# A change to a kernel

A Trainium2 kernel in raw Bass. Each change is traced through the code before it is run; then its result is given, and at the end why.

## The kernel

This version passes the check below. Parts that the changes do not touch are left out, as marked.

~~~python
import concourse.bass as bass
from concourse import mybir
from contextlib import ExitStack
import numpy as np
class Counter:
    def __init__(self, handle, unit=1):
        self.handle, self.unit, self.value = handle, unit, 0
    def give(self):
        self.value += self.unit
        return self, self.value
class Queue:
    def __init__(self, counter):
        self.steps, self.counter = [], counter
    def do(self, make, *marks, counter=None, quiet=False):
        mark = None if quiet else (counter or self.counter).give()
        self.steps.append((make, marks, mark))
        return mark
    def emit(self, engine):
        reached = {}
        for make, marks, mark in self.steps:
# ... lines 21 to 25 left out
            if mark is not None:
                instruction.then_inc(mark[0].handle, mark[0].unit)
def recurrent_gated_moe(nc: bass.Bass, x, w13t, w2t, router_wt, router_b, gate_wt, gate_b_row, state_wt, input_wt,
                        state_b, input_b, rec_at, out_wt, out_b_row, ln_w, ln_b, out, x_parts_dram, y_dram, ys_dram):
    f32, f16, bf16, i32, u32 = (mybir.dt.float32, mybir.dt.float16, mybir.dt.bfloat16, mybir.dt.int32,
                                mybir.dt.uint32)
    ALU, ACT, AX = mybir.AluOpType, mybir.ActivationFunctionType, mybir.AxisListType
    P = 128
    T, D = x.shape
    KD = D // P
    NT = T // P
    E = router_wt.shape[2]
    N = rec_at.shape[0]
    F = w2t.shape[0]
    TOPK = 4
    ROUTE_SCALE = 2.5
    EPS = 1e-5
    BT = 4
    NB = NT // BT
    BW = BT * P
    G = P // N
# ... lines 47 to 49 left out
    XS, WS = 16.0, 64.0
    DESCALE = 1.0 / (XS * WS)
    NBLK = T * TOPK // P + E
# ... lines 53 to 58 stand in the diff
        def sb(name, shape, dt=f32):
            return ctx.enter_context(nc.sbuf_tensor(name, shape, dt))
        def sem(name, unit=1):
            return Counter(ctx.enter_context(nc.semaphore(name)), unit)
        x_sb = sb("x_sb", [P, NT, D])
# ... lines 64 to 77 stand in the diff
        newton = sb("newton", [P, 2, NT])
        rstd2 = sb("rstd2", [P, 2, NT])
# ... lines 80 to 82 left out
        before_h = sb("before_h", [P, P], f16)
        ones_h = sb("ones_h", [P, P], f16)
# ... lines 85 to 88 left out
        lnb_sb = sb("lnb_sb", [P, KD])
        router_f = sb("router_f", [P, KD, E])
        router_p = sb("router_p", [P, 2, KD, E], f16)
        router_bias = sb("router_bias", [P, E])
# ... lines 93 to 95 left out
        state_bias = sb("state_bias", [P, 1])
        rec_bd = sb("rec_bd", [P, P])
        bias_rows = sb("bias_rows", [3, 2, D], bf16)
# ... lines 99 to 106 left out
        token_of = sb("token_of", [P, NBLK], u32)
        row_of = sb("row_of", [P, NBLK], u32)
# ... lines 109 to 117 stand in the diff
            at[0] += width
# ... lines 119 to 147 stand in the diff
        nblk_f = scratch_of(1)
# ... lines 149 to 163 stand in the diff
        sh_y = xn_f[:, :, :].rearrange("p (s b) d -> p s b d", s=2)
        PW = 2 * 2 * D
# ... lines 166 to 170 left out
        XG_RING, YS_RING = 6, 4
# ... lines 172 to 178 left out
        FIN_RING = 8
        fin_ring = w_all[:, :, :].rearrange("p e w -> p (e w)")[:, 0:FIN_RING * 2 * (TOPK + 1) * D].bitcast(f32)\
            .rearrange("p (r k d) -> p r k d", r=FIN_RING, k=TOPK + 1)
        bank = [ctx.enter_context(nc.psum_tensor(f"bank{i}", [P, 512], f32)) for i in range(8)]
        s_pe, s_act, s_dve, s_pool = sem("pe_done"), sem("act_done"), sem("dve_done"), sem("pool_done")
        pe, act, dve, pool, sync = Queue(s_pe), Queue(s_act), Queue(s_dve), Queue(s_pool), Queue(None)
        def load(dst, src, name, *marks, queue=None):
            return (queue or sync).do(lambda e: e.dma_start(dst, src), *marks, counter=sem(name, 16))
        XL = 4
        x_view = x.rearrange("(n p) d -> p n d", p=P)
        x_in = [load(x_sb[:, n:n + XL, :], x_view[:, n:n + XL, :], f"x_in{n}") for n in range(0, NT, XL)]
        router_in = load(router_f[:, :, :], router_wt, "router_in", queue=act)
# ... lines 191 to 203 stand in the diff
        z = [pool.do(lambda e, t=t: e.memset(t, 0.0)) for t in
             (ident_h[:, :], ident_f[:, :], shift_f[:, :], rec_bd[:, :], state_pad[:, :, :, :])]
# ... lines 206 to 209 left out
        ones_ready = [pool.do(lambda e, t=t: e.memset(t, 1.0)) for t in
                      (ones_col[:, :], ones_row3[:, :], ones_h[:, :], before_h[:, :], tri_h[:, :, :])]
        before_ready = pool.do(lambda e: e.affine_select(out=before_h[:, :], in_=before_h[:, :], compare_op=ALU.is_gt,
                                                         fill=0.0, base=0, pattern=[[1, P]], channel_multiplier=-1),
                               ones_ready[3])
        for j, cmp in enumerate((ALU.is_ge, ALU.is_gt)):
            tri_ready = pool.do(lambda e, j=j, cmp=cmp: e.affine_select(
# ... lines 217 to 228 stand in the diff
                             counter=s_bd)
# ... lines 230 to 265 stand in the diff
            rstd_ready.append(dve.do(lambda e: e.tensor_tensor(rstd2[:, :, r], rstd2[:, :, r], newton[:, :, r], ALU.mult), y))
        TP = [bank[0], bank[1]]
        tp = {"n": 0, "free": [(), ()]}
        def transposed(src_of, dst, ready, engine, *extra):
# ... lines 270 to 274 left out
            view = tb.rearrange("p (k t) -> p k t", k=KD) if len(dst.shape) == 3 else tb
            copy = (lambda e: e.activation(dst, view, ACT.Copy)) if engine is act else (lambda e: e.tensor_copy(dst, view))
# ... lines 277 to 326 stand in the diff
        ysh_view = ys_dram.rearrange("(n p) d -> p n d", p=P)
        def shared_up(b):
            for half, bk in ((0, SG), (1, SU)):
                steps = [(k, px, pw) for k in range(KD) for px, pw in SPLIT3]
                for j, (k, px, pw) in enumerate(steps):
                    m = pe.do(lambda e, half=half, bk=bk, j=j, k=k, px=px, pw=pw:
                              e.matmul(bk[:, :], w_shared[:, pw * WG + (2 * k + half) * F:pw * WG + (2 * k + half + 1) * F],
# ... lines 334 to 340 stand in the diff
            shared["h"] = (hh, pool.do(lambda e: e.tensor_tensor(sh_parts[:, 1, :], sh_h, sh_parts[:, 0, :], ALU.subtract),
                                       hh))
        def shared_down(b):
            frees = []
            for half, bk in ((0, SG), (1, SU)):
                for i2 in range(2):
                    i = half * 2 + i2
                    for j, (ph, pw) in enumerate(SPLIT3):
                        m = pe.do(lambda e, i=i, i2=i2, j=j, ph=ph, pw=pw, bk=bk:
                                  e.matmul(bk[:, i2 * D:(i2 + 1) * D], sh_parts[:, ph, i * P:(i + 1) * P],
                                           w_shared[:, 2 * WG + pw * W2:2 * WG + (pw + 1) * W2], start=j == 0,
                                           stop=j == 2), *shared["h"], quiet=not (i2 == 1 and j == 2))
# ... lines 353 to 398 stand in the diff
            m = dve.do(lambda e: e.tensor_copy(nblk_f[0:E, :], count_i[0:E, 1:2]), m)
            nb = dve.do(lambda e: e.tensor_copy(nblk_h[0:E, :], nblk_f[0:E, 0:1].to_broadcast([E, P])), m)
            pe.do(lambda e: e.matmul(SMALL[:, 32:32 + E], nblk_h[0:E, :], tri_h[:, 1, :], start=True, stop=True), nb,
                  tri_ready, quiet=True)
# ... lines 403 to 422 stand in the diff
            a = dve.do(lambda e: e.tensor_scalar(part_i[:, 0, :], slot_i, P - 1, None, ALU.bitwise_and), m)
# ... lines 424 to 450 stand in the diff
                                                            None, ALU.min), R["eb"])
        def route_weights():
# ... lines 453 to 455 left out
            m = dve.do(lambda e: e.tensor_tensor(topk_w[:, :, :], topk_w[:, :, :],
                                                 norm[:, :, None].to_broadcast([P, NT, TOPK]), ALU.mult), m)
            R["weights"] = dve.do(lambda e: e.tensor_scalar(topk_w[:, :, :], topk_w[:, :, :], ROUTE_SCALE / WS, None,
# ... lines 459 to 464 stand in the diff
                                                  state_sum[:, :, None, :].to_broadcast([P, KD, G, N])), ssum)
            for k in range(KD):
                sw = dve.do(lambda e, k=k: e.tensor_scalar(state_w[:, k, :], state_sum[:, k, :], lnw_sb[:, k:k + 1], WS,
                                                           ALU.mult, ALU.mult), ssum, lnw_in)
            hi = dve.do(lambda e: e.tensor_copy(state_pad[:, 0, :, MID:P], state_w[:, :, :]), sw, z[4])
            R["state_w"] = dve.do(lambda e: e.tensor_tensor(state_pad[:, 1, :, MID:P], state_w[:, :, :],
# ... lines 471 to 485 stand in the diff
            s_br = sem("bias_rows_in", 16)
            for j in range(3):
                part = dve.do(lambda e, j=j: e.tensor_copy(bias_part[:, j, :, :], bias_f[:, :, :]), b1, last)
                if j < 2:
                    last = dve.do(lambda e, j=j: e.tensor_tensor(bias_f[:, :, :], bias_f[:, :, :], bias_part[:, j, :, :],
                                                                 ALU.subtract), part)
                R["bias_rows"] = sync.do(lambda e, j=j: e.dma_start(bias_rows[j:j + 1, :, :], bias_part[:, j, :, :]), part,
                                         counter=s_br)
            for k in range(KD):
                gw = dve.do(lambda e, k=k: e.tensor_scalar(gate_f[:, k, :], gate_f[:, k, :], lnw_sb[:, k:k + 1], WS,
                                                           ALU.mult, ALU.mult), mm, lnw_in)
            hi = dve.do(lambda e: e.tensor_copy(gate_p[:, 0, :, :], gate_f[:, :, :]), gw)
# ... lines 498 to 504 stand in the diff
            for i in range(BT):
                Z["zn"] = dve.do(lambda e, n=b * BT + i, i=i: e.tensor_scalar(
# ... lines 507 to 519 left out
        def z_input(b):
            ready, Z["ev"] = tuple(Z["ev"][-2:]), []
            Z["ready"] = ready
            steps = [(k, pz, pw) for k in range(KD) for pz, pw in SPLIT3]
            for j, (k, pz, pw) in enumerate(steps):
# ... lines 525 to 531 stand in the diff
                steps = [(k, pz, pw) for k in range(KD) for pz, pw in SPLIT3]
# ... lines 533 to 540 stand in the diff
            gs = act.do(lambda e: e.activation(mix_sb[:, n:n + 2, :].rearrange("p n d -> p (n d)"), GATE[:, :],
                                               ACT.Tanh, scale=0.5 * DESCALE), gm, R["weights"])
# ... lines 543 to 547 left out
        SP = [bank[6], bank[7]]
# ... lines 549 to 579 left out
        s_xg = [sem(f"x_gathered{i}", 16) for i in range(XG_RING)]
        s_ys = [sem(f"y_scattered{i}", 16) for i in range(YS_RING)]
        M = {"gathered": {}, "xg_read": {}, "xT": {}, "gu": {}, "gu_free": {}, "h": {}, "ht_free": (), "yp_free": (),
# ... lines 583 to 707 left out
        def out_weights():
            outw_in = sync.do(lambda e: e.dma_start(zn_f[:, 1, :], out_wt), *Z["f"], counter=sem("outw_in", 16))
# ... lines 710 to 713 left out
            s_ow = sem("outw_placed", 16)
# ... lines 715 to 721 left out
        def out_mix(n):
# ... lines 723 to 736 left out
            O["free"][n % 2] = (a,)
            O["mix", n] = dve.do(lambda e, n=n: e.scalar_tensor_tensor(
# ... lines 739 to 763 stand in the diff
        for b in range(NB):
            side += [(z_norm, b), (z_hi, b), (z_lo, b), (z_transpose, b, 0), (z_transpose, b, 1), (z_input, b),
# ... lines 766 to 795 left out
        s_yin = [sem(f"y_in{i}", 16) for i in range(FIN_RING)]
        y_view = y_dram[0:T * TOPK, :].rearrange("(n p k) d -> p n k d", p=P, k=TOPK)
        s_out = [sem(f"out_stored{i}", 16) for i in range(FIN_RING)]
# ... lines 799 to 844 left out
def kernel(**inputs):
# ... lines 846 to 848 left out
    P = 128
    B, S, D = a["L0_attn_x"].shape
# ... lines 851 to 878 left out
    tokens, topk = B * S, 4
# ... lines 880 to 885 left out
~~~

## The check

Each version is built for the chip and then run in the instruction-level simulator with its race detector on. The run must end, and the outputs must be finite and agree with the reference within bounds. A version can fail by a data race, a semaphore race, a deadlock, NaN or inf, wrong values, a read of memory that it has not written, or a refusal by the build. The simulator fills memory that was never written with NaN and refuses most reads of bytes that still belong to an earlier tile.

## Change 1, to the kernel above

~~~diff
--- before.py
+++ after.py
@@ -53,6 +53,7 @@
     NPAIR = NBLK // 2
     WG, W2 = KD * 2 * F, D
     WE = 2 * WG + 2 * W2
+    STAGES = 4
     SPLIT3 = ((0, 0), (0, 1), (1, 0))
     ctx = ExitStack()
     with ctx:
@@ -64,14 +65,13 @@
         mix_sb = sb("mix_sb", [P, NT, D])
         w_all = sb("w_all", [P, E, WE], f16)
         w_shared = sb("w_shared", [P, WE], f16)
-        w_stage = sb("w_stage", [P, 2, WG + W2])
+        w_stage = sb("w_stage", [P, STAGES, WG + W2])
         xT = sb("xT", [P, 2, KD, T], f16)
         xn_f = sb("xn_f", [P, BT, D])
         xn_parts = sb("xn_parts", [P, 2, BT, 2, D], f16)
         zn_f = sb("zn_f", [P, BT, D])
         zn_parts = sb("zn_parts", [P, BT, 2, D], f16)
         zT = sb("zT", [P, 2, KD, BW], f16)
-        stats = sb("stats", [P, 6])
         mean_var = sb("mean_var", [P, NT, 2])
         var2 = sb("var2", [P, 2, NT])
         root2 = sb("root2", [P, 2, NT])
@@ -109,9 +109,8 @@
         expert_of = sb("expert_of", [1, NBLK], i32)
         hT_sb = sb("hT_sb", [P, 2, 2, 2, P], f16)
         h_parts = sb("h_parts", [P, 2, 2, 2, F], f16)
-        iota_lo = sb("iota_lo", [P, P])
-        iota_blk = sb("iota_blk", [P, NBLK])
-        pad_row = sb("pad_row", [P, NBLK])
+        iota_lo = sb("iota_lo", [P, P], f16)
+        iota_blk = sb("iota_blk", [P, NBLK], f16)
         scratch, at = mix_sb[:, :, :].rearrange("p n d -> p (n d)"), [0]
         def scratch_of(width, pattern=None, dt=f32, rows=P, **dims):
             v = scratch[0:rows, at[0]:at[0] + width]
@@ -119,29 +118,25 @@
             assert at[0] <= NT * D
             v = v if dt is f32 else v.bitcast(dt)
             return v.rearrange(pattern, **dims) if pattern else v
-        bias_in = scratch_of(2 * D, "p (b d) -> p b d", rows=1, b=2)
-        bias_f = scratch_of(2 * D, "p (b d) -> p b d", rows=1, b=2)
-        bias_part = scratch_of(3 * D, "p (j b d) -> p j b d", dt=bf16, rows=1, j=3, b=2)
-        gate_f = scratch_of(KD * D, "p (k d) -> p k d", k=KD)
-        state_f = scratch_of(2 * KD * N, "p (i k n) -> p i k n", i=2, k=KD)
-        state_sum = scratch_of(KD * N, "p (k n) -> p k n", k=KD)
-        state_rep = scratch_of(KD * G * N, "p (k g n) -> p k g n", k=KD, g=G)
-        state_w = scratch_of(KD * N, "p (k n) -> p k n", k=KD)
-        set_up_size = at[0]
         scores = scratch_of(NT * E, "p (n e) -> p n e", e=E)
+        idx_h = scratch_of(NT * TOPK // 2, "p (n k) -> p n k", dt=f16, k=TOPK)
+        chosen = scratch_of(TOPK * NT * E // 2, "p (n k e) -> p n k e", dt=f16, k=TOPK, e=E)
+        chosen_any = scratch_of(NT * E // 2, "p (n e) -> p n e", dt=f16, e=E)
+        chosen_2 = scratch_of(BT * E, "p (n k e) -> p n k e", dt=f16, n=BT, k=2)
+        chosen_batch = scratch_of(E // 2, dt=f16)
+        chosen_before = scratch_of((NB + 1) * E // 2, "p (b e) -> p b e", dt=f16, e=E)
+        slot_e = scratch_of(NT * E, "p (n e) -> p n e", e=E)
+        picked_at = at[0]
         biased = scratch_of(NT * E, "p (n e) -> p n e", e=E)
         top8 = scratch_of(NT * 8, "p (n e) -> p n e", e=8)
         idx8 = scratch_of(NT * 8, "p (n e) -> p n e", dt=u32, e=8)
-        idx_f = scratch_of(NT * TOPK, "p (n k) -> p n k", k=TOPK)
-        chosen = scratch_of(TOPK * NT * E // 2, "p (k n e) -> p k n e", dt=f16, k=TOPK, e=E)
-        chosen_any = scratch_of(NT * E // 2, "p (n e) -> p n e", dt=f16, e=E)
-        slot_e = scratch_of(NT * E, "p (n e) -> p n e", e=E)
-        picked = scratch_of(NT * E, "p (n e) -> p n e", e=E)
+        at[0] = picked_at
+        picked = scratch_of(NT * TOPK * E, "p (n k e) -> p n k e", k=TOPK, e=E)
         slot_f = scratch_of(NT * TOPK, "p (n k) -> p n k", k=TOPK)
         slot_i = scratch_of(NT * TOPK, dt=i32)
         part_i = scratch_of(2 * NT * TOPK, "p (i n) -> p i n", dt=i32, i=2)
         slot_lo = scratch_of(NT * TOPK, "p (n k) -> p n k", k=TOPK)
-        slot_hi = scratch_of(NT * TOPK, "p (n k) -> p n k", k=TOPK)
+        slot_hi = scratch_of(NT * TOPK // 2, "p (n k) -> p n k", dt=f16, k=TOPK)
         entry = scratch_of(NT * TOPK, "p (n k) -> p n k", k=TOPK)
         norm = scratch_of(NT)
         count_i = scratch_of(2, dt=i32)
@@ -149,15 +144,30 @@
         nblk_h = scratch_of(P // 2, dt=f16)
         blk_end = scratch_of(1)
         blk_start = scratch_of(E)
-        at[0] = 0
         ended = scratch_of(NBLK)
+        pad_row = scratch_of(NBLK)
+        stats = scratch_of(NT * 6, "p (n i) -> p n i", i=6)
         empty = scratch_of(NBLK)
         rows_f = scratch_of(NBLK)
         rows_i = scratch_of(NBLK, dt=i32)
-        LO_RING = 4
-        lo_hot = scratch_of(LO_RING * P, "p (r s) -> p r s", r=LO_RING)
-        hi_hot = scratch_of(LO_RING * NBLK, "p (r s) -> p r s", r=LO_RING)
-        assert at[0] <= set_up_size
+        HOT_RING = 2
+        lo_hot = scratch_of(HOT_RING * TOPK * P // 2, "p (r k s) -> p r k s", dt=f16, r=HOT_RING, k=TOPK)
+        hi_hot = scratch_of(HOT_RING * TOPK * NBLK // 2, "p (r k s) -> p r k s", dt=f16, r=HOT_RING, k=TOPK)
+        stage = [w_stage[:, i, :] for i in range(STAGES)]
+        stages, used = w_stage[:, :, :].rearrange("p s w -> p (s w)"), [0]
+        def stage_of(width, pattern=None, **dims):
+            v = stages[:, used[0]:used[0] + width]
+            used[0] += width
+            assert used[0] <= STAGES * (WG + W2)
+            return v.rearrange(pattern, **dims) if pattern else v
+        gate_f = stage_of(KD * D, "p (k d) -> p k d", k=KD)
+        state_f = stage_of(2 * KD * N, "p (i k n) -> p i k n", i=2, k=KD)
+        state_rep = stage_of(KD * G * N, "p (k g n) -> p k g n", k=KD, g=G)
+        state_sum = stage_of(KD * N, "p (k n) -> p k n", k=KD)
+        state_w = stage_of(KD * N, "p (k n) -> p k n", k=KD)
+        bias_in = stage_of(2 * D, "p (b d) -> p b d", b=2)[0:1]
+        bias_f = stage_of(2 * D, "p (b d) -> p b d", b=2)[0:1]
+        bias_part = stage_of(3 * D)[0:1].bitcast(bf16).rearrange("p (j b d) -> p j b d", j=3, b=2)
         sh_silu = xn_parts[:, 0, 0:2, :, :].rearrange("p b i d -> p (b i d)").bitcast(f32)
         sh_h = xn_parts[:, 0, 2:4, :, :].rearrange("p b i d -> p (b i d)").bitcast(f32)
         sh_parts = xn_parts[:, 1, 0:2, :, :].rearrange("p b i d -> p b (i d)")
@@ -191,13 +201,8 @@
         rb_in = load(router_bias[:, :], router_b.broadcast_to([P, E]), "rb_in", queue=act)
         lnw_in = load(lnw_sb[:, :], ln_w, "lnw_in", queue=act)
         lnb_in = load(lnb_sb[:, :], ln_b, "lnb_in", queue=act)
-        gate_in = load(gate_f[:, :, :], gate_wt, "gate_in", queue=act)
-        state_in = load(state_f[:, 0, :, :], state_wt, "state_in", queue=act)
-        input_in = load(state_f[:, 1, :, :], input_wt, "input_in", queue=act)
         sb_in = load(sbias[:, 0:1], state_b, "sb_in", queue=act)
         ib_in = load(sbias[:, 1:2], input_b, "ib_in", queue=act)
-        gb_in = load(bias_in[:, 0, :], gate_b_row, "gb_in", queue=act)
-        ob_in = load(bias_in[:, 1, :], out_b_row, "ob_in", queue=act)
         def diagonal(t, fill_base, zeroed, width=P):
             return pool.do(lambda e: e.affine_select(out=t, in_=t, compare_op=ALU.not_equal, fill=1.0, base=fill_base,
                                                      pattern=[[-1, width]], channel_multiplier=1), zeroed)
@@ -217,12 +222,15 @@
                 out=tri_h[:, j, :], in_=tri_h[:, j, :], compare_op=cmp, fill=0.0, base=0, pattern=[[1, E]],
                 channel_multiplier=-1), ones_ready[4])
         iota_e = iota_blk[:, 0:E]
+        ROW_SHIFT, ROW_BASE = 13, 127 << 10
         def iota(t, pattern, base, step):
             return pool.do(lambda e: e.iota(t, pattern=pattern, base=base, channel_multiplier=step,
                                             allow_small_or_imprecise_dtypes=True))
         iotas = [iota(iota_lo[:, :], [[1, P]], 0, 0), iota(iota_blk[:, :], [[1, NBLK]], 0, 0),
-                 iota(entry[:, :, :], [[P * TOPK, NT], [1, TOPK]], 1, TOPK),
-                 iota(pad_row[:, :], [[P, NBLK]], T * TOPK + 1, 1)]
+                 iota(entry[:, :, :].bitcast(i32), [[P * TOPK, NT], [1, TOPK]], ROW_BASE, TOPK),
+                 iota(pad_row[:, :], [[P, NBLK]], T * TOPK + ROW_BASE, 1)]
+        entry_ready = dve.do(lambda e: e.tensor_scalar(entry[:, :, :].bitcast(i32), entry[:, :, :].bitcast(i32), ROW_SHIFT,
+                                                       None, ALU.logical_shift_left), iotas[2])
         s_bd = sem("rec_in", 16)
         for g in range(G):
             rec_in = sync.do(lambda e, g=g: e.dma_start(rec_bd[g * N:(g + 1) * N, g * N:(g + 1) * N], rec_at), z[3],
@@ -230,36 +238,44 @@
         r_hi = dve.do(lambda e: e.tensor_scalar(router_p[:, 0, :, :], router_f[:, :, :], WS, None, ALU.mult), router_in)
         r_lo = dve.do(lambda e: e.scalar_tensor_tensor(out=router_p[:, 1, :, :], in0=router_f[:, :, :], scalar=WS,
                                                        in1=router_p[:, 0, :, :], op0=ALU.mult, op1=ALU.subtract), r_hi)
-        stage_free, w_ready = [(), ()], {}
-        def prepare_weights(n, e_idx):
+        stage_free, w_ready, staged = [()] * STAGES, {}, {}
+        s_w13 = [sem(f"w13_in{i}", 16) for i in range(STAGES)]
+        s_w2 = [sem(f"w2_in{i}", 16) for i in range(STAGES)]
+        ORDER_E = (E, *range(E))
+        def load_weights(n):
+            e_idx, i = ORDER_E[n], n % STAGES
+            staged[n] = (
+                sync.do(lambda q: q.dma_start(stage[i][:, 0:WG], w13t[:, e_idx, :]), *stage_free[i], counter=s_w13[i]),
+                sync.do(lambda q: q.dma_start(stage[i][:, WG:WG + W2], w2t[:, e_idx, :]), *stage_free[i], counter=s_w2[i]))
+        def split_weights(n):
+            e_idx, st = ORDER_E[n], stage[n % STAGES]
             dst = w_shared[:, :] if e_idx == E else w_all[:, e_idx, :]
-            st = w_stage[:, n % 2, :]
-            a = sync.do(lambda q: q.dma_start(st[:, 0:WG], w13t[:, e_idx, :]), *stage_free[n % 2], counter=s_w13[n % 2])
-            b = sync.do(lambda q: q.dma_start(st[:, WG:WG + W2], w2t[:, e_idx, :]), *stage_free[n % 2], counter=s_w2[n % 2])
-            cols = [(dst[:, 0:WG], dst[:, WG:2 * WG], st[:, 0:WG], a),
-                    (dst[:, 2 * WG:2 * WG + W2], dst[:, 2 * WG + W2:WE], st[:, WG:WG + W2], b)]
             marks = []
-            for hi, lo, src, mark in cols:
-                h = act.do(lambda q, hi=hi, src=src: q.activation(hi, src, ACT.Copy, scale=WS), mark)
-                marks.append(dve.do(lambda q, hi=hi, lo=lo, src=src: q.scalar_tensor_tensor(
-                    out=lo, in0=src, scalar=WS, in1=hi, op0=ALU.mult, op1=ALU.subtract), h))
-            stage_free[n % 2] = tuple(marks)
-            w_ready[e_idx] = tuple(marks)
-        s_w13 = [sem(f"w13_in{i}", 16) for i in range(2)]
-        s_w2 = [sem(f"w2_in{i}", 16) for i in range(2)]
-        SB = NT // 4
-        rstd_ready = []
+            for hi, lo, src in ((dst[:, 0:WG], dst[:, WG:2 * WG], st[:, 0:WG]),
+                                (dst[:, 2 * WG:2 * WG + W2], dst[:, 2 * WG + W2:WE], st[:, WG:WG + W2])):
+                w = act.do(lambda q, src=src: q.activation(src, src, ACT.Copy, scale=WS), *staged[n])
+                h = act.do(lambda q, hi=hi, src=src: q.activation(hi, src, ACT.Copy), w)
+                marks.append(pool.do(lambda q, hi=hi, lo=lo, src=src: q.tensor_tensor(lo, src, hi, ALU.subtract), h))
+            stage_free[n % STAGES], w_ready[e_idx] = (marks[1],), (h, marks[1])
+            if n + STAGES <= E:
+                load_weights(n + STAGES)
+        for n in range(STAGES):
+            load_weights(n)
+        SB = NT // 2
+        rstd_ready, stats_of = [], {}
         def norm_stats(q):
             r = slice(q * SB, (q + 1) * SB)
-            mv = None
             for n in range(q * SB, (q + 1) * SB):
-                st = dve.do(lambda e, n=n: e.bn_stats(stats[:, :], x_sb[:, n, :]), x_in[n // XL], *((mv,) if mv else ()))
-                mv = dve.do(lambda e, n=n: e.bn_aggr(mean_var[:, n, :], stats[:, :]), st)
+                st = dve.do(lambda e, n=n: e.bn_stats(stats[:, n, :], x_sb[:, n, :]), x_in[n // XL])
+            for n in range(q * SB, (q + 1) * SB):
+                mv = dve.do(lambda e, n=n: e.bn_aggr(mean_var[:, n, :], stats[:, n, :]), st)
             v = mean_var[:, r, 1]
             a = dve.do(lambda e: e.tensor_scalar(var2[:, 0, r], v, 1.0, EPS, ALU.mult, ALU.add), mv)
             b = dve.do(lambda e: e.tensor_scalar(var2[:, 1, r], v, 1.0 + EPS, EPS * EPS, ALU.mult, ALU.add), mv)
-            s = act.do(lambda e: e.activation(root2[:, :, r], var2[:, :, r], ACT.Sqrt), a, b)
-            y = dve.do(lambda e: e.reciprocal(rstd2[:, :, r], root2[:, :, r]), s)
+            stats_of[q] = act.do(lambda e: e.activation(root2[:, :, r], var2[:, :, r], ACT.Sqrt), a, b)
+        def norm_scale(q):
+            r = slice(q * SB, (q + 1) * SB)
+            y = dve.do(lambda e: e.reciprocal(rstd2[:, :, r], root2[:, :, r]), stats_of[q])
             y = dve.do(lambda e: e.tensor_tensor(newton[:, :, r], rstd2[:, :, r], rstd2[:, :, r], ALU.mult), y)
             y = dve.do(lambda e: e.tensor_tensor(newton[:, :, r], newton[:, :, r], var2[:, :, r], ALU.mult), y)
             y = dve.do(lambda e: e.tensor_scalar(newton[:, :, r], newton[:, :, r], -0.5 * XS, 1.5 * XS, ALU.mult, ALU.add), y)
@@ -277,50 +293,96 @@
             ev = engine.do(copy, t, *extra)
             tp["free"][s], tp["n"] = (ev,), tp["n"] + 1
             return t, ev
-        ROUTE = bank[2]
-        parts_free, xf_free, xT_ready, xp_out = {0: (), 1: ()}, (), {}, []
+        ROUTE = [bank[2], bank[7]]
+        parts_free, xf_free, xT_ready, xp_out, xn_made = [(), ()], [(), ()], {}, [], {}
         s_xp = [sem(f"x_parts_out{i}", 16) for i in range(2)]
         xp_view = x_parts_dram.rearrange("(n p) (i d) -> p n i d", p=P, i=2)
-        def x_batch(b):
-            nonlocal xf_free
+        def x_norm(b):
             ready, s = rstd_ready[b * BT // SB], b % 2
+            xf = (xn_f, zn_f)[s]
             for i in range(BT):
-                nx = dve.do(lambda e, n=b * BT + i, i=i: e.tensor_scalar(xn_f[:, i, :], x_sb[:, n, :], mean_var[:, n, 0:1],
+                nx = dve.do(lambda e, n=b * BT + i, i=i: e.tensor_scalar(xf[:, i, :], x_sb[:, n, :], mean_var[:, n, 0:1],
                                                                          rstd2[:, 0, n:n + 1], ALU.subtract, ALU.mult),
-                            ready, *xf_free)
-            xh = act.do(lambda e: e.activation(xn_parts[:, s, :, 0, :], xn_f[:, :, :], ACT.Copy), nx, *parts_free[s])
-            xl = dve.do(lambda e: e.tensor_tensor(xn_parts[:, s, :, 1, :], xn_f[:, :, :], xn_parts[:, s, :, 0, :],
-                                                  ALU.subtract), xh, *parts_free[s])
-            xf_free = (xl,)
-            to_dram = sync.do(lambda e: e.dma_start(xp_view[:, b * BT:(b + 1) * BT, :, :], xn_parts[:, s, :, :, :]), xl,
-                              counter=s_xp[s])
-            xp_out.append(to_dram)
-            made = []
+                            ready, *xf_free[s])
+            xh = act.do(lambda e: e.activation(xn_parts[:, s, :, 0, :], xf[:, :, :], ACT.Copy), nx, *parts_free[s])
+            xl = pool.do(lambda e: e.tensor_tensor(xn_parts[:, s, :, 1, :], xf[:, :, :], xn_parts[:, s, :, 0, :],
+                                                   ALU.subtract), xh, *parts_free[s])
+            xf_free[s], xn_made[b] = (xl,), (xh, xl)
+            xp_out.append(sync.do(lambda e: e.dma_start(xp_view[:, b * BT:(b + 1) * BT, :, :], xn_parts[:, s, :, :, :]), xl,
+                                  counter=s_xp[s]))
+        def x_transpose(b):
+            s, made = b % 2, []
             for part in range(2):
                 t, ev = transposed(lambda j, part=part: xn_parts[:, s, j % BT, part, (j // BT) * P:(j // BT + 1) * P],
-                                   xT[:, part, :, b * BW:(b + 1) * BW], (xl if part else xh,), dve if part else act)
+                                   xT[:, part, :, b * BW:(b + 1) * BW], (xn_made[b][part],), dve if part else act)
                 made.append(ev)
-            parts_free[s] = (t, to_dram)
+            parts_free[s] = (t, xp_out[b])
             xT_ready[b] = tuple(made)
+        R, RANK = {"scored": {}}, bank[3]
         def route_batch(b):
+            cols = slice(b * BT * E, (b + 1) * BT * E)
             order = [(pa, pw, k) for k in range(KD) for pa in range(2) for pw in range(2)]
             for n in range(b * BT, (b + 1) * BT):
                 for j, (pa, pw, k) in enumerate(order):
                     rt = pe.do(lambda e, n=n, j=j, pa=pa, pw=pw, k=k:
-                               e.matmul(ROUTE[:, n * E:(n + 1) * E], xT[:, pa, k, n * P:(n + 1) * P],
+                               e.matmul(ROUTE[b % 2][:, n * E:(n + 1) * E], xT[:, pa, k, n * P:(n + 1) * P],
                                         router_p[:, pw, k, :], start=j == 0, stop=j == len(order) - 1),
-                               *xT_ready[b], r_lo, quiet=j < len(order) - 1)
-            return rt
-        for q in range(2):
-            norm_stats(q)
-        for b in range(NB):
-            if b in (1, 3):
-                norm_stats(2 + b // 2)
-            x_batch(b)
+                               *xT_ready[b], r_lo, *R["scored"].get(b - 2, ()), quiet=j < len(order) - 1)
+            R["sc"] = act.do(lambda e: e.activation(scores[:, :, :].rearrange("p n e -> p (n e)")[:, cols], ROUTE[b % 2][:, cols],
+                                                    ACT.Sigmoid, scale=DESCALE), rt)
+            R["scored"][b] = (R["sc"],)
+        def choose_batch(b):
+            r, first = slice(b * BT, (b + 1) * BT), b * BT
+            bi = dve.do(lambda e: e.tensor_tensor(biased[:, r, :], scores[:, r, :],
+                                                  router_bias[:, None, :].to_broadcast([P, BT, E]), ALU.add),
+                        R["sc"], rb_in)
+            for n in range(first, first + BT):
+                mx = dve.do(lambda e, n=n: e.max(top8[:, n, :], biased[:, n, :]), bi)
+            for n in range(first, first + BT):
+                ix = dve.do(lambda e, n=n: e.max_index(idx8[:, n, :], top8[:, n, :], biased[:, n, :]), mx)
+            m = dve.do(lambda e: e.tensor_copy(idx_h[:, r, :], idx8[:, r, 0:TOPK]), ix)
+            m = dve.do(lambda e: e.tensor_tensor(
+                chosen[:, r, :, :].rearrange("p n k e -> p (n k) e"),
+                idx_h[:, r, :].rearrange("p n k -> p (n k)")[:, :, None].to_broadcast([P, BT * TOPK, E]),
+                iota_e[:, None, :].to_broadcast([P, BT * TOPK, E]), ALU.is_equal), m, iotas[1])
+            def add(out_, a, c, *marks):
+                return dve.do(lambda e: e.tensor_tensor(out_, a, c, ALU.add), *marks)
+            m = add(chosen_2[:, :, :, :], chosen[:, r, 0:2, :], chosen[:, r, 2:4, :], m)
+            any_ = add(chosen_any[:, r, :], chosen_2[:, :, 0, :], chosen_2[:, :, 1, :], m)
+            m = add(chosen_2[:, 0:2, 0, :], chosen_any[:, first:first + 2, :], chosen_any[:, first + 2:first + 4, :], any_)
+            m = add(chosen_batch if b else chosen_before[:, 1, :], chosen_2[:, 0, 0, :], chosen_2[:, 1, 0, :], m)
+            before = R.get("before")
             if b:
-                route_batch(b - 1)
-        rt = route_batch(NB - 1)
-        prepare_weights(0, E)
+                m = add(chosen_before[:, b + 1, :], chosen_before[:, b, :], chosen_batch, m)
+            R["before"] = m
+            out_of = RANK[:, first * E:(first + BT) * E]
+            pe.do(lambda e: e.matmul(out_of, before_h[:, :], chosen_any[:, r, :].rearrange("p n e -> p (n e)"), start=True,
+                                     stop=False), any_, before_ready, quiet=True)
+            if b:
+                pe.do(lambda e: e.matmul(out_of.rearrange("p (t e) -> p t e", e=E), ones_h[:, :],
+                                         chosen_before[:, b:b + 1, :].to_broadcast([P, BT, E]), start=False, stop=False),
+                      before, ones_ready[2], quiet=True)
+            for i in range(BT - 1):
+                R["rank"] = pe.do(lambda e, i=i: e.matmul(
+                    RANK[:, (first + i + 1) * E:(first + BT) * E].rearrange("p (t e) -> p t e", e=E), ones_h[:, :],
+                    chosen_any[:, first + i:first + i + 1, :].to_broadcast([P, BT - 1 - i, E]), start=False,
+                    stop=i == BT - 2), ones_ready[2], quiet=i < BT - 2)
+        norm_stats(0)
+        norm_stats(1)
+        norm_scale(0)
+        for b in range(NB + 3):
+            if b < NB:
+                x_norm(b)
+            if b == 0:
+                norm_scale(1)
+            if 0 <= b - 1 < NB:
+                x_transpose(b - 1)
+            if 0 <= b - 2 < NB:
+                route_batch(b - 2)
+            if b < NB:
+                split_weights(b)
+            if 0 <= b - 3 < NB:
+                choose_batch(b - 3)
         SG, SU = bank[4], bank[5]
         shared = {"free": (), "y_free": [(), ()], "out": []}
         s_sy = [sem(f"shared_y_out{i}", 16) for i in range(2)]
@@ -334,7 +396,7 @@
                                        xT[:, px, k, b * BW:(b + 1) * BW], start=j == 0, stop=j == len(steps) - 1),
                               *w_ready[E], *xT_ready[b], *shared["free"], quiet=j < len(steps) - 1)
                 if half == 0:
-                    sg = act.do(lambda e: e.activation(sh_silu, SG[:, :], ACT.Silu, scale=DESCALE), m)
+                    sg = act.do(lambda e: e.activation(sh_silu, SG[:, :], ACT.Silu, scale=DESCALE), m, *xp_out[-2:])
             hf = dve.do(lambda e: e.scalar_tensor_tensor(out=sh_h, in0=SU[:, :], scalar=DESCALE, in1=sh_silu,
                                                          op0=ALU.mult, op1=ALU.mult), m, sg)
             hh = act.do(lambda e: e.activation(sh_parts[:, 0, :], sh_h, ACT.Copy), hf)
@@ -353,46 +415,16 @@
                 ev = act.do(lambda e, half=half, bk=bk: e.activation(sh_y[:, half, :, :],
                                                                      bk[:, :].rearrange("p (b d) -> p b d", b=2),
                                                                      ACT.Copy, scale=1.0 / WS), m,
-                            *shared["y_free"][half], *xf_free)
+                            *shared["y_free"][half], *xf_free[0])
                 o = sync.do(lambda e, half=half: e.dma_start(ysh_view[:, b * BT + half * 2:b * BT + half * 2 + 2, :],
                                                              sh_y[:, half, :, :]), ev, counter=s_sy[half])
                 shared["y_free"][half] = (o,)
                 frees.append(ev)
             shared["free"], shared["last"] = tuple(frees), m
-        RANK, SMALL, TABLE = bank[3], bank[6], bank[7]
-        R = {}
-        def route_scores():
-            R["sc"] = act.do(lambda e: e.activation(scores[:, :, :].rearrange("p n e -> p (n e)"), ROUTE[:, :],
-                                                    ACT.Sigmoid, scale=DESCALE), rt)
-            bi = dve.do(lambda e: e.tensor_tensor(biased[:, :, :], scores[:, :, :],
-                                                  router_bias[:, None, :].to_broadcast([P, NT, E]), ALU.add),
-                        R["sc"], rb_in)
-            for n in range(NT):
-                mx = dve.do(lambda e, n=n: e.max(top8[:, n, :], biased[:, n, :]), bi)
-            for n in range(NT):
-                ix = dve.do(lambda e, n=n: e.max_index(idx8[:, n, :], top8[:, n, :], biased[:, n, :]), mx)
-            R["xf"] = dve.do(lambda e: e.tensor_copy(idx_f[:, :, :], idx8[:, :, 0:TOPK]), ix)
-        def route_masks():
-            for k in range(TOPK):
-                R["oh"] = dve.do(lambda e, k=k: e.tensor_tensor(
-                    chosen[:, k, :, :], idx_f[:, :, k:k + 1].to_broadcast([P, NT, E]),
-                    iota_e[:, None, :].to_broadcast([P, NT, E]), ALU.is_equal), R["xf"], iotas[1])
-            m = dve.do(lambda e: e.tensor_tensor(chosen_any[:, :, :], chosen[:, 0, :, :], chosen[:, 1, :, :], ALU.add),
-                       R["oh"])
-            for k in (2, 3):
-                m = dve.do(lambda e, k=k: e.tensor_tensor(chosen_any[:, :, :], chosen_any[:, :, :], chosen[:, k, :, :],
-                                                          ALU.add), m)
-            pe.do(lambda e: e.matmul(RANK[:, :], before_h[:, :], chosen_any[:, :, :].rearrange("p n e -> p (n e)"),
-                                     start=True, stop=False), m, before_ready, quiet=True)
-            for n in range(NT - 1):
-                R["rank"] = pe.do(lambda e, n=n: e.matmul(
-                    RANK[:, (n + 1) * E:NT * E].rearrange("p (t e) -> p t e", e=E), ones_h[:, :],
-                    chosen_any[:, n:n + 1, :].to_broadcast([P, NT - 1 - n, E]), start=False, stop=n == NT - 2),
-                    ones_ready[2], quiet=n < NT - 2)
-            for n in range(NT):
-                c = pe.do(lambda e, n=n: e.matmul(SMALL[0:E, 0:1], chosen_any[:, n, :], ones_h[:, 0:1], start=n == 0,
-                                                  stop=n == NT - 1), *([R["sb_done"]] if n == 0 else []),
-                          quiet=n < NT - 1)
+        SMALL, TABLE = bank[6], bank[7]
+        def route_blocks():
+            c = pe.do(lambda e: e.matmul(SMALL[0:E, 0:1], chosen_before[:, NB, :], ones_h[:, 0:1], start=True, stop=True),
+                      R["before"])
             m = dve.do(lambda e: e.tensor_scalar(count_i[0:E, 0:1], SMALL[0:E, 0:1], float(P - 1), None, ALU.add), c)
             m = dve.do(lambda e: e.tensor_scalar(count_i[0:E, 1:2], count_i[0:E, 0:1], 7, None,
                                                  ALU.arith_shift_right), m)
@@ -403,20 +435,17 @@
             be = pe.do(lambda e: e.matmul(SMALL[0:E, 64:65], tri_h[:, 0, :], nblk_h[0:E, 0:1], start=True, stop=True))
             bs = dve.do(lambda e: e.tensor_copy(blk_start[:, :], SMALL[:, 32:32 + E]), be)
             be = dve.do(lambda e: e.tensor_copy(blk_end[0:E, :], SMALL[0:E, 64:65]), be)
-            m = dve.do(lambda e: e.scalar_tensor_tensor(
+            R["slot_e"] = dve.do(lambda e: e.scalar_tensor_tensor(
                 out=slot_e[:, :, :], in0=blk_start[:, None, :].to_broadcast([P, NT, E]), scalar=float(P),
                 in1=RANK[:, :].rearrange("p (n e) -> p n e", e=E), op0=ALU.mult, op1=ALU.add), bs, R["rank"])
-            d = dve.do(lambda e: e.tensor_scalar(ended[0:E, :], iota_blk[0:E, :], blk_end[0:E, 0:1], None, ALU.is_ge), be,
-                       R["bias_rows"])
+            d = dve.do(lambda e: e.tensor_scalar(ended[0:E, :], iota_blk[0:E, :], blk_end[0:E, 0:1], None, ALU.is_ge), be)
             R["eb"] = pe.do(lambda e: e.matmul(SMALL[0:1, 128:128 + NBLK], ones_col[0:E, :], ended[0:E, :], start=True,
                                                stop=True), d, ones_ready[0])
-            R["slot_e"] = m
         def pick(dst, src, ready):
-            m = ready
-            for k in range(TOPK):
-                m = dve.do(lambda e, k=k: e.tensor_tensor(picked[:, :, :], chosen[:, k, :, :], src, ALU.mult), m)
-                m = dve.do(lambda e, k=k: e.tensor_reduce(dst[:, :, k], picked[:, :, :], AX.X, ALU.add), m)
-            return m
+            m = dve.do(lambda e: e.tensor_tensor(picked[:, :, :, :], chosen[:, :, :, :],
+                                                 src[:, :, None, :].to_broadcast([P, NT, TOPK, E]), ALU.mult), ready)
+            return dve.do(lambda e: e.tensor_reduce(dst[:, :, :].rearrange("p n k -> p (n k)"),
+                                                    picked[:, :, :, :].rearrange("p n k e -> p (n k) e"), AX.X, ALU.add), m)
         def route_slots():
             m = pick(slot_f, slot_e[:, :, :], R["slot_e"])
             m = dve.do(lambda e: e.tensor_copy(slot_i, slot_f[:, :, :].rearrange("p n k -> p (n k)")), m)
@@ -424,27 +453,34 @@
             b = dve.do(lambda e: e.tensor_scalar(part_i[:, 1, :], slot_i, 7, None, ALU.arith_shift_right), m)
             dve.do(lambda e: e.tensor_copy(slot_lo[:, :, :].rearrange("p n k -> p (n k)"), part_i[:, 0, :]), a)
             R["slots"] = dve.do(lambda e: e.tensor_copy(slot_hi[:, :, :].rearrange("p n k -> p (n k)"), part_i[:, 1, :]), b)
-        hot_free = [()] * LO_RING
+        hot_free = [()] * HOT_RING
+        POOL_HOTS = (1, 2)
         def table_tile(n):
+            r, marks = n % HOT_RING, []
             for k in range(TOPK):
-                r = (n * TOPK + k) % LO_RING
-                lo = dve.do(lambda e, k=k, r=r: e.tensor_scalar(lo_hot[:, r, :], iota_lo[:, :], slot_lo[:, n, k:k + 1],
-                                                                entry[:, n, k:k + 1], ALU.is_equal, ALU.mult),
-                            R["slots"], iotas[2], *hot_free[r])
-                hi = (pool if k % 4 == 3 else dve).do(
-                    lambda e, k=k, r=r: e.tensor_scalar(hi_hot[:, r, :], iota_blk[:, :], slot_hi[:, n, k:k + 1], None,
-                                                        ALU.is_equal), R["slots"], R["bias_rows"], *hot_free[r])
-                m = pe.do(lambda e, k=k, r=r: e.matmul(TABLE[:, 0:NBLK], lo_hot[:, r, :], hi_hot[:, r, :],
-                                                       start=n == 0 and k == 0, stop=n == NT - 1 and k == TOPK - 1),
-                          lo, hi)
-                hot_free[r] = (m,)
+                marks.append((pool if k >= TOPK - POOL_HOTS[n % 2] else dve).do(
+                    lambda e, k=k: e.tensor_scalar(lo_hot[:, r, k, :], iota_lo[:, :], slot_lo[:, n, k:k + 1],
+                                                   entry[:, n, k:k + 1], ALU.is_equal, ALU.mult),
+                    R["slots"], iotas[0], entry_ready, *hot_free[r]))
+            marks.append(dve.do(lambda e: e.tensor_tensor(
+                hi_hot[:, r, :, :], iota_blk[:, None, :].to_broadcast([P, TOPK, NBLK]),
+                slot_hi[:, n, :, None].to_broadcast([P, TOPK, NBLK]), ALU.is_equal), R["slots"], *hot_free[r]))
+            for k in range(TOPK):
+                m = pe.do(lambda e, k=k: e.matmul(TABLE[:, 0:NBLK], lo_hot[:, r, k, :], hi_hot[:, r, k, :],
+                                                  start=n == 0 and k == 0, stop=n == NT - 1 and k == TOPK - 1),
+                          *marks, quiet=k < TOPK - 1)
+            hot_free[r] = (m,)
             R["table"] = m
         def finish_table():
-            a = dve.do(lambda e: e.tensor_scalar(empty[:, :], TABLE[:, 0:NBLK], 0.0, None, ALU.is_equal), R["table"])
-            m = dve.do(lambda e: e.tensor_tensor(empty[:, :], empty[:, :], pad_row[:, :], ALU.mult), a, iotas[3])
-            m = dve.do(lambda e: e.tensor_tensor(rows_f[:, :], empty[:, :], TABLE[:, 0:NBLK], ALU.add), m)
-            R["rows"] = dve.do(lambda e: e.tensor_scalar(row_of[:, :], rows_f[:, :], -1.0, None, ALU.add), m)
-            m = dve.do(lambda e: e.tensor_scalar(rows_i[:, :], rows_f[:, :], -1.0, float(T * TOPK - 1), ALU.add, ALU.min), m)
+            m = dve.do(lambda e: e.tensor_copy(rows_f[:, :], TABLE[:, 0:NBLK]), R["table"])
+            a = dve.do(lambda e: e.scalar_tensor_tensor(out=empty[:, :], in0=rows_f[:, :], scalar=0.0, in1=pad_row[:, :],
+                                                        op0=ALU.is_equal, op1=ALU.mult), m, iotas[3])
+            m = dve.do(lambda e: e.tensor_scalar(rows_i[:, :], rows_f[:, :].bitcast(i32), ROW_SHIFT, None,
+                                                 ALU.logical_shift_right), m)
+            m = dve.do(lambda e: e.tensor_tensor(rows_f[:, :], empty[:, :], rows_i[:, :], ALU.add), m, a)
+            R["rows"] = dve.do(lambda e: e.tensor_scalar(row_of[:, :], rows_f[:, :], -float(ROW_BASE), None, ALU.add), m)
+            m = dve.do(lambda e: e.tensor_scalar(rows_i[:, :], rows_f[:, :], -float(ROW_BASE), float(T * TOPK - 1), ALU.add,
+                                                 ALU.min), m)
             R["tokens"] = dve.do(lambda e: e.tensor_scalar(token_of[:, :].bitcast(i32), rows_i[:, :], 2, None,
                                                            ALU.arith_shift_right), m)
             R["experts"] = dve.do(lambda e: e.tensor_scalar(expert_of[:, :], SMALL[0:1, 128:128 + NBLK], float(E - 1),
@@ -459,6 +495,12 @@
                                                             ALU.mult), m)
         MID = P - N
         def small_weights():
+            free = tuple(m for marks in stage_free for m in marks)
+            gate_in = load(gate_f, gate_wt, "gate_in", *free)
+            state_in = load(state_f[:, 0, :, :], state_wt, "state_in", *free)
+            input_in = load(state_f[:, 1, :, :], input_wt, "input_in", *free)
+            gb_in = load(bias_in[:, 0, :], gate_b_row, "gb_in", *free)
+            ob_in = load(bias_in[:, 1, :], out_b_row, "ob_in", *free)
             ssum = dve.do(lambda e: e.tensor_tensor(state_sum[:, :, :], state_f[:, 0, :, :], state_f[:, 1, :, :], ALU.add),
                           state_in, input_in)
             srep = dve.do(lambda e: e.tensor_copy(state_rep[:, :, :, :],
@@ -471,15 +513,15 @@
                                                             state_pad[:, 0, :, MID:P], ALU.subtract), hi)
             for k in range(KD):
                 mm = pe.do(lambda e, k=k: e.matmul(SMALL[:, 0:1], state_rep[:, k, :, :].rearrange("p g n -> p (g n)"),
-                                                   lnb_sb[:, k:k + 1], start=k == 0, stop=k == KD - 1), srep, lnb_in)
+                                                   lnb_sb[:, k:k + 1], start=k == 0, stop=k == KD - 1), srep, lnb_in, R["experts"])
             b = dve.do(lambda e: e.tensor_tensor(state_bias[:, :], sbias[:, 0:1], sbias[:, 1:2], ALU.add), sb_in, ib_in)
             R["state_bias"] = dve.do(lambda e: e.tensor_tensor(state_bias[:, :], state_bias[:, :], SMALL[:, 0:1], ALU.add),
                                      b, mm)
-            R["sb_done"] = R["state_bias"]
             for k in range(KD):
                 mm = pe.do(lambda e, k=k: e.matmul(TABLE[0:1, 0:D], lnb_sb[:, k:k + 1], gate_f[:, k, :], start=k == 0,
-                                                   stop=k == KD - 1), gate_in, lnb_in)
+                                                   stop=k == KD - 1), gate_in, lnb_in, R["tokens"], R["rows"])
             b0 = dve.do(lambda e: e.tensor_tensor(bias_f[:, 0, :], bias_in[:, 0, :], TABLE[0:1, 0:D], ALU.add), gb_in, mm)
+            R["bias_0"] = b0
             b1 = dve.do(lambda e: e.tensor_scalar(bias_f[:, 0, :], bias_f[:, 0, :], 1.0 / DESCALE, None, ALU.mult), b0)
             last = dve.do(lambda e: e.tensor_scalar(bias_f[:, 1, :], bias_in[:, 1, :], 1.0 / DESCALE, None, ALU.mult),
                           ob_in)
@@ -498,7 +540,7 @@
             R["gate_w"] = dve.do(lambda e: e.tensor_tensor(gate_p[:, 1, :, :], gate_f[:, :, :], gate_p[:, 0, :, :],
                                                            ALU.subtract), hi)
         U, GATE = bank[6], bank[7]
-        Z = {"f": (), "parts": (), "T": (), "gate": ()}
+        Z = {"f": xf_free[1], "parts": (), "T": (), "gate": ()}
         gate_ready = {}
         def z_norm(b):
             ready = rstd_ready[b * BT // SB]
@@ -525,7 +567,7 @@
                 R["u"] = pe.do(lambda e, j=j, k=k, pz=pz, pw=pw:
                                e.matmul(U[:, :], state_pad[:, pw, k, MID - b * N:MID - b * N + P], zT[:, pz, k, :],
                                         start=b == 0 and j == 0, stop=b == NB - 1 and j == len(steps) - 1),
-                               *ready, R["state_w"], R["experts"], quiet=j < len(steps) - 1)
+                               *ready, R["state_w"], R["state_bias"], quiet=j < len(steps) - 1)
         def z_gate(b, half):
             for i2 in range(2):
                 i = half * 2 + i2
@@ -533,8 +575,8 @@
                 for j, (k, pz, pw) in enumerate(steps):
                     pe.do(lambda e, i=i, i2=i2, j=j, k=k, pz=pz, pw=pw:
                           e.matmul(GATE[:, i2 * D:(i2 + 1) * D], zT[:, pz, k, i * P:(i + 1) * P], gate_p[:, pw, k, :],
-                                   start=j == 0, stop=False), R["gate_w"], *Z["ready"], *Z["gate"], R["tokens"],
-                          R["rows"], quiet=True)
+                                   start=j == 0, stop=False), R["gate_w"], R["bias_0"], *Z["ready"], *Z["gate"],
+                          quiet=True)
                 gm = pe.do(lambda e, i2=i2: e.matmul(GATE[:, i2 * D:(i2 + 1) * D], ones_row3[:, :], bias_rows[:, 0, :],
                                                      start=False, stop=True), R["bias_rows"], ones_ready[1])
             n = b * BT + half * 2
@@ -739,25 +781,22 @@
                 out=mix_sb[:, n, :], in0=xn_f[:, n % BT, :], scalar=1.0 / XS, in1=mix_sb[:, n, :], op0=ALU.mult,
                 op1=ALU.add), a, q)
             O["q", n] = (O["mix", n],)
-        small_weights()
-        route_scores()
+        route_blocks()
         shared_up(0)
-        route_masks()
+        route_slots()
         shared_down(0)
-        shared_up(1)
-        route_slots()
-        shared_down(1)
         for n in range(NT):
             table_tile(n)
-            if n % 4 == 1 and 2 + n // 4 < NB:
-                shared_up(2 + n // 4)
-            if n % 4 == 3 and 2 + n // 4 < NB:
-                shared_down(2 + n // 4)
-            if n % 2 == 0:
-                prepare_weights(1 + n // 2, n // 2)
+            if n % 4 == 1 and 1 + n // 4 < NB:
+                shared_up(1 + n // 4)
+            if n % 4 == 3 and 1 + n // 4 < NB:
+                shared_down(1 + n // 4)
+            if n % 3 == 0 and NB + n // 3 <= E:
+                split_weights(NB + n // 3)
         finish_table()
         route_weights()
-        all_w = tuple(m for e_idx in range(E) for m in w_ready[e_idx])[-2:]
+        small_weights()
+        all_w = w_ready[E - 1]
         gu_first = (R["sc"], R["slot_e"])
         M["yp_free"], M["ht_free"] = shared["free"], shared["free"]
         side = []
~~~

### Trace

1. Hunks in order.
- `STAGES = 4`; `w_stage` doubles; `stats` and `pad_row` move into the `mix_sb` scratch; `iota_lo` and `iota_blk` become f16.
- Scratch is relaid: `picked` overlays `biased`, `top8`, `idx8`; `lo_hot` and `hi_hot` become f16 rings of 2; `gate_f`, `state_*`, `bias_*` overlay `w_stage`.
- Five loads move into `small_weights`.
- `entry` and `pad_row` iotas use `ROW_BASE`; `entry` is shifted left by 13.
- `load_weights`/`split_weights` on `s_w13[i]`, `s_w2[i]`; `norm_stats` is split.
- `ROUTE` is banks 2 and 7; `x_norm` alternates `xn_f`/`zn_f`; routing is per batch; `RANK` is bank 3.
- `sg` gains `xp_out[-2:]`; `route_blocks`, `pick`, `table_tile`, `finish_table` are rewritten.
- Waits change in `small_weights`, `z_input`, `z_gate`; the program is reordered.

2. Sizes. The old code read `ROUTE[:, :]` (512 columns) into NT·E scores. Its `prepare_weights(1 + n // 2, n // 2)` covered NT/2 experts. With E = NT/2 that gives NT = 32, E = 16, NB = 8, T = 4096, NBLK = 144. `GATE[:, :]` feeds two tiles, so D = 256. `split_weights` runs for b = 0..7, then for 8 + n//3 at n = 0, 3, …, 24, which is 8..16. All 17 entries of `ORDER_E` are covered.

3. Scratch limit NT·D = 8192 words. Before `picked_at`: 512+64+1024+256+64+8+72+512 = 2512. `picked` takes 2048, giving 4560. Slot arrays: 128+128+256+128+64+128+32 = 864, giving 5424. Counts: 2+1+64+1+16 = 84, giving 5508. Then 144+144+192+144·3 = 912, giving 6420. Hot rings: 512+576, giving 7508, inside the assert. `stage_of` needs 512+small+512+512+768 words against 4·768 = 3072 if F = 128. That leaves 768 for 2·(2N)+256+2N+2N = 256+8N, so N ≤ 64 fits; N is not printed. `w_stage` grows 6144 bytes per partition, the iotas give back about 1100, and the SBUF total cannot be formed.

4. Stage ring. Load n+4 waits on `marks[1]`, the second pool subtract, with `s_w13[i]` at 16, 32, … and one DMA in flight per semaphore. Is `st[:, 0:WG]` free? Its last reader is `marks[0]`, earlier on pool. The Trainium skill, GPSIMD Engine Reference, says consecutive Pool instructions are no barrier between cores, but an instruction completes only when all eight cores finish it, each core taking instructions in turn. Completion of `marks[1]` therefore covers `marks[0]`. The act reads precede through `h`. In-place `w` is followed by `h` with a wait.

5. Bank 7 as `ROUTE[1]`, then `TABLE`. Route matmuls of batch b wait on `scored[b-2]`. The last sigmoid feeds `choose_batch(7)`, `R["before"]`, `R["slots"]`, and the table matmuls wait on marks behind `R["slots"]`. In trip b, `route_batch(b-2)` runs before `choose_batch(b-3)`, so `R["sc"]` is the sigmoid of a later batch: an over-wait that act satisfies. Cycle test: sigmoid b-2 needs `xT_ready[b-2]`, traced a trip earlier. No cycle arises.

6. `RANK`. Batch b starts with `start=True` on its 64 columns, which clears the bank's bits but keeps the data of finished batches, as the Trainium skill, PSUM — Partial Sum Buffer, states. Each group finishes before the next opens, and the bank is read once after the final `R["rank"]`. `chosen_before[:, 1]` holds batch 0, and batch b reads row b behind `before`. Row 0 is never read. Counts stay at most 32 per partition, exact in f16. `chosen_2` is rewritten next batch behind the `R["sc"]`→`bi`→`m` chain, whose wait on a later dve count covers the earlier readers.

7. `sh_silu`, `sh_h`, `sh_parts` overlay `xn_parts`. `sg` waits on both last DMAs. The transposes of batch 7 precede `m` through `xT_ready`? Of the `xT_ready` marks `shared_up(0)` waits only on `xT_ready[0]`, but its matmuls follow those transposes on pe, and matmuls complete in order, so `m` covers them.

8. `picked` over `biased`: `pick` waits on `slot_e`, a dve mark later than every `max_index`. `ended` no longer aliases the bias area, so dropping `bias_rows` costs nothing.

9. Encoding of `entry`. Row r gives bits (130048 + r) << 13, with 127<<10<<13 = 127<<23, so the value is 1.0 plus 10 mantissa bits, and the exponent is 127 + r>>10. With r up to 16383 the exponent reaches 127+15, value below 2^16: the largest is 2^15·(1+1023/1024) = 65504, exactly the f16 maximum. Every row is exact and finite in `lo_hot`. `slot_hi` ≤ 143 and `iota_lo` ≤ 127 are exact. Both pointer scalars, `slot_lo` and `entry`, are f32, so they share a dtype. `finish_table` shifts right by 13: empty cells give 0 and take `pad_row` = 16384+130048+…, below 2^24. Subtracting `ROW_BASE` recovers the row. The shifted word is positive, below 2^31.

10. Hot ring. `lo_hot[r]` writers wait on `hot_free[r]`, the last matmul of tile n-2. Pool writes k = 3 for even n and k = 2, 3 for odd n, in slices apart from those of dve. Pool operands are all in SBUF. The pool read of `entry` waits on `entry_ready`.

11. `small_weights`. `free` holds the last `marks[1]` of each stage. `SMALL[:, 0:1]` waits on `R["experts"]`, the last dve reader of bank 6; `TABLE[0:1, 0:D]` waits on `R["tokens"]`, behind the copy of `TABLE`. `U` waits on `state_bias`, `GATE` on `bias_0`. In-place scaling of `gate_f` waits on `mm`. `zn_f` is reused behind `xf_free[1]`.

12. Removed waits on `mix_sb`. `gs` writes `mix_sb` over scratch and waits on `R["weights"]` and `gm`. `R["weights"]` follows `finish_table` on dve. The pe reads of `hi_hot` precede `gm`. `pad_row` and `entry` iotas are covered via `iotas[3]`. The `stats` region is first written by `bn_stats` and read only after `st`.

13. `all_w` is `(h, marks[1])` of expert 15, the last split on act and pool, covering earlier experts. `gu_first` keeps `R["sc"]`, now the final sigmoid on bank 7, while the last bank 2 sigmoid is earlier on act. The expert loop that uses these is left out. The mark of `slot_lo`'s copy is not kept, but `R["slots"]` is the next dve count.

14. No printed line gives a certain fault. Open risks are SBUF growth of about 5 KiB, which cannot be totalled, and the stage reload of step 4, the riskiest new access, closed by `stage_free[n % STAGES] ... = (marks[1],)`. The forecast is a pass.

Verdict before the run: it passes the check (chance of passing: 62 in 100).

### Result

The version passed the check.

## Why change 1 passed

A near version failed with a data race:

~~~text
PsumBankConflict: PSUM bank conflict (core 0): PE WRITE(bank2) and the earlier Activation READ(bank2) both use PSUM bank 2, partitions 0-31, and nothing orders them: the earlier instruction is Activation instruction #22 and engine PE is only synchronized with Activation instructions through #21.
Prior Instruction I-9739 : ACT Activation wait:S[pe_done]>=8 out=[dt.float32@mix_sb_set:[[8192, 128], [1, 64]]] in=[dt.float32@bank2_set:[[512, 128], [1, 64]], 0, 0.0009765625, 0] func=ActivationFunctionType.Sigmoid  update:S[act_done]++1
[cut]
~~~

From that version to this one:

~~~diff
--- before.py
+++ after.py
@@ -294,5 +294,5 @@
             tp["free"][s], tp["n"] = (ev,), tp["n"] + 1
             return t, ev
-        ROUTE = bank[2]
+        ROUTE = [bank[2], bank[7]]
         parts_free, xf_free, xT_ready, xp_out, xn_made = [(), ()], [(), ()], {}, [], {}
         s_xp = [sem(f"x_parts_out{i}", 16) for i in range(2)]
@@ -319,5 +319,5 @@
             parts_free[s] = (t, xp_out[b])
             xT_ready[b] = tuple(made)
-        R, RANK = {"cols": {}}, bank[3]
+        R, RANK = {"scored": {}}, bank[3]
         def route_batch(b):
             cols = slice(b * BT * E, (b + 1) * BT * E)
@@ -326,9 +326,10 @@
                 for j, (pa, pw, k) in enumerate(order):
                     rt = pe.do(lambda e, n=n, j=j, pa=pa, pw=pw, k=k:
-                               e.matmul(ROUTE[:, n * E:(n + 1) * E], xT[:, pa, k, n * P:(n + 1) * P],
+                               e.matmul(ROUTE[b % 2][:, n * E:(n + 1) * E], xT[:, pa, k, n * P:(n + 1) * P],
                                         router_p[:, pw, k, :], start=j == 0, stop=j == len(order) - 1),
-                               *xT_ready[b], r_lo, quiet=j < len(order) - 1)
-            R["sc"] = act.do(lambda e: e.activation(scores[:, :, :].rearrange("p n e -> p (n e)")[:, cols], ROUTE[:, cols],
+                               *xT_ready[b], r_lo, *R["scored"].get(b - 2, ()), quiet=j < len(order) - 1)
+            R["sc"] = act.do(lambda e: e.activation(scores[:, :, :].rearrange("p n e -> p (n e)")[:, cols], ROUTE[b % 2][:, cols],
                                                     ACT.Sigmoid, scale=DESCALE), rt)
+            R["scored"][b] = (R["sc"],)
         def choose_batch(b):
             r, first = slice(b * BT, (b + 1) * BT), b * BT
~~~

The weak place is the router bank. The change moves the Sigmoid into `route_batch`, so ScalarE reads one batch's 64 columns while TensorE may already be writing the next batch.

The rule comes from the Trainium skill, PSUM — Partial Sum Buffer: two engines on one bank and quadrant at once collide, even on disjoint columns. The message applies the same rule.

The near version had `ROUTE = bank[2]`. A route matmul of batch b waits on `*xT_ready[b]`, whose act mark is the transpose copy traced just before the Sigmoid of batch b-1. That fits the message: PE is synchronized with Activation through #21, and the Sigmoid I-9739 reading bank2 is #22. The message is cut before naming the PE write, but the first PE write to bank2 traced after that Sigmoid is the next batch's first route matmul, and its waits reach only the act copy before the Sigmoid.

`ROUTE = [bank[2], bank[7]]` with `ROUTE[b % 2]` decides the case, because neighbouring batches now use different banks. The previous reader of a bank is the Sigmoid of batch b-2, and `*R["scored"].get(b - 2, ())` waits on it. By trace order, the act mark in `xT_ready[b]` already comes after that Sigmoid, so the wait alone looks redundant (not run). Bank 7's later use as `TABLE` waits on `R["slots"]`, behind the last Sigmoid.

On a chip the near version could raise `PSUM_COLLISION` (not run).

The trace in hindsight. The forecast was right. Step 5 came nearest to the deciding place, but it rested on the `scored[b-2]` wait, not on the bank alternation. It never tested batch b against the Sigmoid of batch b-1, which for b = 1 only the bank alternation separates. Step 14 ranked the stage reload riskiest instead.

One claim in step 5 is false at the last trip: "`R["sc"]` is the sigmoid of a later batch". At b = 10 no `route_batch` runs, so `choose_batch(7)` waits on its own Sigmoid, which suffices.

The sums 2512, 7508, 6144 and 65504 recount correctly. Step 3 assumed F = 128, and step 13 rested on the left-out expert loop. The pass settles the SBUF space doubt and both asserts.

To carry over. When a single PSUM evacuation is split into per-batch reads inside the matmul loop, check for each batch's first matmul which reader of the same bank may still be running. Disjoint columns do not separate them; a different bank or a wait on that reader does.
